# Transformer layer with banded attention, ternary feed-forward and post-layer normalisation

A Trainium2 kernel in raw Bass, and a series of changes to it. Each change is traced through the code, then its result is given.

The kernel takes 16 rows of 512 positions through windowed attention with 16 heads and a feed-forward network with ternary weights, each followed by layer normalisation. `steps` unrolls the first four and the last three passes around `eng.Fori(2, B - 2)`; every pass handles four quads of heads, and each quad walks a `SIDE` list into which `weave` sets twelve score units and twelve maximum units. PE writes scores to `PST`, scores for the maxima to `PMX` and, but for the weight totals, all other products to the shared banks `PG`; ACT takes exponentials and writes the high parts of split values, DVE takes maxima and statistics, Pool masks and fills constants, and SP issues the DMAs. Hand-written semaphores order everything: `s_stf` and `s_exp` pass score banks between PE and ACT, `bank_free` waits for the last reader of a shared bank, and `s_const` announces the constant tiles.

## The inputs

The reference program's inputs, by name, type and shape:

~~~text
L0_attn_x: float32 [16, 512, 256]
L0_attn_Wqkv: float32 [256, 768]
L0_attn_bqkv: float32 [768]
L0_attn_Wout: float32 [256, 256]
L0_attn_bout: float32 [256]
L0_ffn_W1: float32 [1024, 256]
L0_ffn_b1: float32 [1024]
L0_ffn_W2: float32 [256, 1024]
L0_ffn_b2: float32 [256]
~~~

## The kernel

This version passes the check below. Parts that the changes do not touch are left out, as marked.

~~~python
from contextlib import ExitStack
import concourse.bass as bass
from concourse import mybir
F32 = mybir.dt.float32
F32R = mybir.dt.float32r
ALU = mybir.AluOpType
ACT = mybir.ActivationFunctionType
P = 128
B, S, D = 16, 512, 256
H, DH, W = 16, 16, 128
FF = 1024
NB = S // W
KC = D // P
FC = FF // P
QUADS = H // 4
TB = S // P
EPS = 1e-5
SCALE = 1.0 / 16.0
MASKED = -1e30
CONSTANTS = 8
PCOL = {1: (0, 384, 0, 384), 2: (768, 384, 128, 384), 3: (1536, 512, 256, 256), 0: (1792, 512, 0, 256)}
PW = 2560
SIDE = [
    [("qk", 0), "nmt", "pva", "pvb", "ut", ("vp", 0), ("ot", 0), ("ot", 1), ("qk", 1), ("qk", 2), ("op", 0),
     ("op", 1)],
    [("ln1", 0), ("ln1", 1), ("ln1", 2), ("vp", 1), "nmt", ("ln1", 3), "pva", "pvb", ("x1", 0), ("x1", 1),
     ("x1", 2), ("x1", 3), ("qk", 3), ("x1t", 0), ("x1t", 1), "ut", ("f1", 0, 0)],
    [("f1", 0, 1), ("xs", 0), ("f1", 0, 2), ("f1", 0, 3), ("xs", 1), "pva", "nmt", "pvb", ("f2", 0), "ut",
     ("f1", 1, 0)],
    [("f1", 1, 1), "nmt", "xr", ("ln2", 0), ("ln2", 1), ("f1", 1, 2), "pva", "pvb", ("f1", 1, 3), "ut", ("f2", 1),
     ("ln2", 2), ("ln2", 3)],
]
COST = {"qk": (3072, 6), "vp": (3072, 12), "op": (3072, 12), "ut": (1024, 4), "ot": (1024, 4), "x1t": (1024, 4),
        "nmt": (256, 1), "f1": (2560, 10), "f2": (8192, 32), "pva": (3200, 2), "pvb": (3200, 2)}
UNITS = 12
BLOCKS = ((1,), (2,), (3, 0))
N_MAX = 3
SCORES_AT = (0.72, 0.88)
MAXIMA_AT = (0.36, 0.88)
LAG = {"ln1": 1, "ln2": 1, "qk": 1, "ot": 1, "x1t": 0, "f1": 0, "op": 1, "ut": 0, "f2": 1}
N_SHARED = 6 - N_MAX
USES_BANK = {"pva", "ut", "qk", "ot", "op", "vp", "x1t", "f1", "f2", "nmt"}
POST = {"ot", "op", "ln1", "x1", "x1t", "f1", "f2", "ln2"}
def name_of(step):
    return step if isinstance(step, str) else step[0]
def banks():
    out, n = {}, 0
    for v in range(QUADS):
        for step in SIDE[v]:
            if name_of(step) in USES_BANK:
                out[(v, step)] = n % N_SHARED
                n += 1
        out[(v, "pvb")] = out[(v, "pva")]
    return out
NEEDS = {"ot": "ut", "op": "ot", "f1": "x1t", "f2": "f1"}
def weave():
    out = []
    for v in range(QUADS):
        total = sum(COST.get(name_of(s), (0, 0))[0] for s in SIDE[v])
        units = [((i + SCORES_AT[0]) / UNITS * total * SCORES_AT[1], "scores", i) for i in range(UNITS)]
        units += [((i + MAXIMA_AT[0]) / UNITS * total * MAXIMA_AT[1], "max", i) for i in range(UNITS)]
        units.sort()
        at, slot = 0, []
        for s in SIDE[v]:
            cost, places = COST.get(name_of(s), (0, 0))
            slot.append([(int((pos - at) / cost * places), kind, i)
                         for pos, kind, i in units if cost and at <= pos < at + cost])
            at += cost
        out.append(slot)
    return out
BANK = banks()
WOVEN = weave()
def stages(at):
    if at is None:
        return True, True, True, True
    return 0 <= at < B, 1 <= at <= B, 0 <= at + 1 < B, 0 <= at + 2 < B
def row_of(v, step, at):
    attn, post, nxt, nxt2 = stages(at)
    name = name_of(step)
    if name in POST:
        return (-1, None) if post else None
    if name in ("qk", "vp"):
        return (1, None) if nxt else None
    if name == "xs":
        return (2, None) if nxt2 else None
    if name == "xr":
        return (0, None) if attn else None
    if name == "nmt":
        if v < 3:
            return (0, v + 1) if attn else None
        return (1, 0) if nxt else None
    if v == 0:
        return (-1, 3) if post else None
    return (0, v - 1) if attn else None
def max_quad(v, at):
    attn, _, nxt, _ = stages(at)
    if v < 2:
        return (0, v + 2) if attn else None
    return (1, v - 2) if nxt else None
def dve_order(v):
    out, late, maxima = [], [], 0
    def due(now):
        while late and late[0][0] <= now:
            out.append(("side", late.pop(0)[1]))
    for step, woven in zip(SIDE[v], WOVEN[v]):
# ... lines 106 to 115 left out
        due(maxima)
    due(UNITS + 100)
    return out
def steps(eng, step):
    for at in (-2, -1, 0, 1):
        step(at, at)
    with eng.Fori(2, B - 2) as b:
        step(b, None)
    for at in (B - 2, B - 1, B):
        step(at, at)
def in_register(eng, count):
    if isinstance(count, int):
        return count
    reg = eng.alloc_register()
    eng.reg_mov(reg, count)
    return eng.snap(reg)
def postln_layer(nc, xT, x, wqkv, bqk, bv, wout, bout, w1T, b1, w2T, b2, out):
    ctx = ExitStack()
    with ctx:
        def sb(name, shape, dt=F32):
            return ctx.enter_context(nc.sbuf_tensor(name, shape, dt))
        def sem(name):
            return ctx.enter_context(nc.semaphore(name))
        WQKV = [sb("wqkv_hi", [P, KC, 3 * D], F32R), sb("wqkv_lo", [P, KC, 3 * D], F32R)]
        WOUT = [sb("wout_hi", [P, KC, D], F32R), sb("wout_lo", [P, KC, D], F32R)]
        W1Q = sb("w1q", [P, KC, FF], F32R)
        W2Q = sb("w2q", [P, FC, D], F32R)
        B1 = sb("b1_rows", [2, FF], F32R)
        ONES2 = sb("ones_rows", [2, S // 2], F32R)
        BQK = sb("bqk", [P, 4])
        BV = sb("bv_cols", [P, KC])
        BOUT = sb("bout_rep", [P, D])
        B2 = sb("b2_rep", [P, D])
        IDN = sb("identity", [P, P])
        ONES = sb("ones", [P, P])
        BAND = sb("band", [P, 3 * W])
        XRAW = sb("x_raw", [P, KC, S])
        XT = [sb("xT_hi", [P, KC, S], F32R), sb("xT_lo", [P, KC, S], F32R)]
        QK = [[sb(f"qk{j}_hi", [P, S], F32R), sb(f"qk{j}_lo", [P, S], F32R)] for j in range(4)]
        SQ = sb("q_stack", [P, 8, S], F32R)
        SK = sb("k_stack", [P, 8, S], F32R)
        VN = sb("v_next", [P, TB, D])
        VAUG = sb("v_aug", [P, QUADS, TB, 4, 32])
        PR = sb("probs", [P, 2, 2, PW])
        U = sb("u", [P, S])
        RC = sb("recip", [P, TB * 4])
        ON = sb("o_norm", [P, TB, D])
        OT = [sb("oT_hi", [P, KC, S], F32R), sb("oT_lo", [P, KC, S], F32R)]
        Y = sb("y", [P, TB, D])
        X1 = sb("x1", [P, TB, D])
        X1T = [sb("x1T_hi", [P, KC, S], F32R), sb("x1T_lo", [P, KC, S], F32R)]
        HID = [sb("hid_hi", [P, FC, S // 2], F32R), sb("hid_lo", [P, FC, S // 2], F32R)]
        RMAX = sb("rmax", [P, 4, NB])
        NM = sb("neg_max", [P, 2, 4, NB])
        NMT = sb("neg_maxT", [8 * NB, 2, W], F32R)
        ST = sb("ln_stats", [P, TB, 6])
        MV1 = sb("ln1_mv", [P, TB, 2])
        MV2 = sb("ln2_mv", [P, TB, 2])
        VE = sb("var_eps", [P, TB])
        HALF = sb("minus_half", [P, TB])
        RS1 = sb("ln1_rstd", [P, TB])
        NEG1 = sb("ln1_neg_mean", [P, TB])
        NMR1 = sb("ln1_neg_mean_rstd", [P, TB])
        RS2 = sb("ln2_rstd", [P, TB])
        ABS = sb("abs_sums", [P, 3])
        THR = sb("thresholds", [P, 4])
        def bank(name):
            return ctx.enter_context(nc.psum_tensor(name, [P, 512], F32))
        PST = [bank("st_a"), bank("st_b")]
        PMX = [bank(f"mx{i}") for i in range(N_MAX)]
        PG = [bank(f"shared{n}") for n in range(N_SHARED)]
        FLAT = "p c n -> p (c n)"
        PRF = PR[:, 1].rearrange("p g w -> p (g w)")
        HALF_W = KC * FF // 2
        WQRAW = PRF[:, 0:KC * 3 * D].rearrange("p (c n) -> p c n", c=KC)
        WORAW = PRF[:, KC * 3 * D:KC * 4 * D].rearrange("p (c n) -> p c n", c=KC)
        W1RAW = [X1[:, :, :].rearrange(FLAT), ON[:, :, :].rearrange(FLAT)]
        W2AT = KC * 4 * D
        W2RAW = [PRF[:, W2AT + HALF_W * k:W2AT + HALF_W * (k + 1)] for k in range(2)]
        B1R = PRF[0:1, W2AT + 2 * HALF_W:W2AT + 2 * HALF_W + FF]
        QTMP = X1T[0][:, :, :].rearrange(FLAT)
        QUANTISED = [(1, 0), (1, 1), (0, 1), (0, 0)]
# ... lines 198 to 200 left out
        s_small = sem("bqk_bv_in")
        s_const = sem("constants")
        s_blank = sem("blank_constants")
        s_dconst = sem("threshold_steps")
# ... lines 205 to 267 left out
        def _(sp):
# ... lines 269 to 271 left out
            def more_weights():
                for k in range(2):
                    sp.dma_start(W1RAW[k], w1T[P * k:P * k + P]).then_inc(s_w1, 16)
                w2_place = PRF[:, W2AT:W2AT + 2 * HALF_W].rearrange("p (c n) -> p c n", c=FC)
                sp.dma_start(w2_place, w2T.rearrange("(c p) n -> p c n", p=P)).then_inc(s_w2, 16)
                sp.dma_start(WORAW, wout.rearrange("(c p) n -> p c n", p=P)).then_inc(s_wo, 16)
                sp.dma_start(B1R, b1[None, :]).then_inc(s_wo, 16)
                sp.dma_start(BOUT[:, :], bout[None, :].to_broadcast([P, D])).then_inc(s_b2, 16)
                sp.dma_start(B2[:, :], b2[None, :].to_broadcast([P, D])).then_inc(s_b2, 16)
            def stack(r, v, first):
                c, ih = v // 2, v % 2
                sp.wait_ge(s_qkh, 4 * r + 2 * c + 2)
                sp.wait_ge(s_qkl, 4 * r + 2 * c + 2)
                if not first:
                    sp.wait_ge(s_stf, 12 * (4 * r - 4 + v) + 12)
                half = slice(64 * ih, 64 * ih + 64)
                heads = slice(4 * ih, 4 * ih + 4)
                for dst, j, terms in ((SQ, 2 * c, (0, 1, 0)), (SK, 2 * c + 1, (0, 0, 1))):
                    for t, part in enumerate(terms):
                        rows = slice(64 * c + 16 * t, 64 * c + 16 * t + 16)
                        sp.dma_start(dst[rows, heads, :].bitcast(F32), QK[j][part][half, :].bitcast(F32)).then_inc(s_stk[v], 16)
            def step(b, at):
                attn, post, nxt, nxt2 = stages(at)
# ... lines 295 to 299 left out
                if at == -2:
                    more_weights()
                    sp.wait_ge(s_const, CONSTANTS)
                if at == 0:
                    sp.wait_ge(s_wsplit_l, 3)
                    sp.dma_start(B1[1:2, :].bitcast(F32), Y[0:1, :, :].rearrange("p t d -> p (t d)")) \
                        .then_inc(s_b1, 16)
                for v in range(QUADS):
# ... lines 308 to 321 left out
                    if q is not None:
# ... lines 323 to 325 left out
                        rows = SQ[64 * c + 48:64 * c + 50, 4 * ih:4 * ih + 4, :].bitcast(F32)
                        sp.dma_start(rows.rearrange("a g (n q) -> a (g n) q", n=NB), NMT[:, vq % 2].bitcast(F32)).then_inc(s_nmin[vq], 16)
                if post:
                    store(b, 1)
            def store(b, hf):
                sp.wait_ge(s_o, 4 * (b - 1) + 2 * hf + 2)
                sp.dma_start(out[bass.ds(b - 1, 1), 256 * hf:256 * hf + 256].rearrange("a (t p) d -> p (a t) d", p=P),
                             X1[:, 2 * hf:2 * hf + 2, :]).then_inc(s_od, 16)
# ... lines 334 to 336 left out
        def _(pe):
            pe.wait_ge(s_const, CONSTANTS)
            pe.wait_ge(s_wsplit_h, 1)
            pe.wait_ge(s_wsplit_l, 1)
            def weight_totals():
                pe.wait_ge(s_abs, 3)
                pe.matmul(PMX[0][:, 0:2], ONES[:, :], ABS[:, 0:2], start=True, stop=False)
                pe.matmul(PMX[0][:, 0:1], ONES[:, :], ABS[:, 2:3], start=False, stop=True).then_inc(s_gam, 1)
                pe.wait_ge(s_thr, 1)
            reader = [None] * N_SHARED
            def bank_free(n, b):
                if reader[n] is not None:
                    s, per_row, count, dr = reader[n]
                    pe.wait_ge(s, per_row * (b + dr) + count)
                return PG[n]
            def scores(b, v, i, at):
                g, u = i // 3, i % 3
                c, hd = v // 2, 4 * (v % 2) + g
                rows = slice(64 * c, 64 * c + 50)
                if i == 0:
                    pe.wait_ge(s_stk[v], 96 * b + 96)
                    pe.wait_ge(s_nmin[v], 16 * b + 16)
                if not (at == 0 and v == 0 and i < 2):
                    pe.wait_ge(s_exp, 12 * (4 * b + v) + i - 1)
                for m in BLOCKS[u]:
                    _, _, q0, n = PCOL[m]
                    col = n * (m == 0)
                    mm = pe.matmul(PST[i % 2][:, col:col + n], SK[rows, hd, W * m:W * m + W],
                                   SQ[rows, hd, q0:q0 + n], start=True, stop=True)
                mm.then_inc(s_stf, 1)
            def max_scores(r, v, i, first):
                g, u = i // 3, i % 3
                c, hd = v // 2, 4 * (v % 2) + g
                rows = slice(64 * c, 64 * c + 48)
                if i == 0:
                    pe.wait_ge(s_stk[v], 96 * r + 96)
                if not (first and v == 0 and i < N_MAX):
                    pe.wait_ge(s_mxr, 12 * (4 * r + v) + i - N_MAX + 1)
                for m in BLOCKS[u]:
                    _, _, k0, n = PCOL[m]
                    col = n * (m == 0)
                    mm = pe.matmul(PMX[i % N_MAX][:, col:col + n], SQ[rows, hd, W * m:W * m + W],
                                   SK[rows, hd, k0:k0 + n], start=True, stop=True)
                mm.then_inc(s_mxf, 1)
            def split3(ps, lhs, rhs, passed):
                terms = [(a, z, kc) for kc in range(KC) for a, z in ((0, 0), (1, 0), (0, 1))]
                for n, (a, z, kc) in enumerate(terms):
                    passed()
                    mm = pe.matmul(ps, lhs(a, kc), rhs(z, kc), start=(n == 0), stop=(n == len(terms) - 1))
                return mm
            def side_work(v, step, b, dr, vq, at, passed):
                name = name_of(step)
                r = b + dr
                first = at is not None and at + dr == 0
                G, n = None, BANK.get((v, step))
                if n is not None:
                    G = PG[n] if name == "pvb" else bank_free(n, b)
                if name == "pva" or name == "pvb":
                    q = 4 * r + vq
                    if name == "pva":
                        pe.wait_ge(s_mask, 2 * q + 2)
                        pe.wait_ge(s_va, q + 1)
                    for m in ((0, 1) if name == "pva" else (2, 3)):
                        passed()
                        col, pitch, q0, width = PCOL[m]
                        for g in range(4):
                            lo = col + pitch * (g % 2)
                            mm = pe.matmul(G[32 * g:32 * g + 32, q0:q0 + width], VAUG[:, vq, m, g, :],
                                           PR[:, vq % 2, g // 2, lo:lo + width], start=(m == 0), stop=(m == 3),
                                           skip_group_check=True)
                    if name == "pvb":
                        mm.then_inc(s_pvf, 1)
                        reader[n] = (s_u, 4, vq + 1, dr)
                elif name == "ut":
                    pe.wait_ge(s_u, 4 * r + vq + 1)
                    for t in range(TB):
                        passed()
                        mm = pe.transpose(G[:, P * t:P * t + P], U[:, P * t:P * t + P], IDN[:, :])
                    mm.then_inc(s_utf, 1)
                    reader[n] = (s_on, 4, vq + 1, dr)
                elif name == "nmt":
                    pe.wait_ge(s_nm, 4 * r + vq + 1)
                    pe.transpose(G[0:8 * NB, 0:W], NM[:, :, :, :].rearrange("p a g n -> p (a g n)"), IDN[:, :]) \
                        .then_inc(s_nmtf, 1)
                    reader[n] = (s_nmt, 4, vq + 1, dr)
                elif name == "qk":
                    j = step[1]
                    if j == 0:
                        pe.wait_ge(s_xh, 2 * r + 2)
                        pe.wait_ge(s_xl, r + 1)
                    cols = slice(P * j, P * j + P)
                    split3(G[:, :], lambda a, kc: WQKV[a][:, kc, cols], lambda z, kc: XT[z][:, kc, :], passed) \
                        .then_inc(s_qkf, 1)
                    reader[n] = (s_qkl, 4, j + 1, dr)
                elif name == "vp":
                    i = step[1]
                    for t in (2 * i, 2 * i + 1):
                        mm = split3(G[:, D * (t % 2):D * (t % 2) + D],
                                    lambda a, kc: XT[a][:, kc, P * t:P * t + P],
                                    lambda z, kc: WQKV[z][:, kc, 2 * D:3 * D], passed)
                    mm.then_inc(s_vf, 1)
                    reader[n] = (s_v, 2, i + 1, dr)
                elif name == "ot":
                    i = step[1]
                    pe.wait_ge(s_on, 4 * r + 4)
                    for t in range(TB):
                        passed()
                        mm = pe.transpose(G[:, P * t:P * t + P], ON[:, t, P * i:P * i + P], IDN[:, :])
                    mm.then_inc(s_otf, 1)
                    reader[n] = (s_otl, 2, i + 1, dr)
                elif name == "op":
# ... lines 448 to 453 left out
                    for t in (2 * i, 2 * i + 1):
                        mm = split3(G[:, D * (t % 2):D * (t % 2) + D],
                                    lambda a, kc: OT[a][:, kc, P * t:P * t + P],
                                    lambda z, kc: WOUT[z][:, kc, :], passed)
                    mm.then_inc(s_opf, 1)
                    reader[n] = (s_y, 2, i + 1, dr)
                elif name == "x1t":
                    i = step[1]
                    pe.wait_ge(s_x1, 4 * r + 4)
                    for t in range(TB):
                        passed()
                        mm = pe.transpose(G[:, P * t:P * t + P], X1[:, t, P * i:P * i + P], IDN[:, :])
                    mm.then_inc(s_x1tf, 1)
                    reader[n] = (s_x1l, 2, i + 1, dr)
                elif name == "f1":
# ... lines 469 to 475 left out
                    for k, f in enumerate((2 * p, 2 * p + 1)):
# ... lines 477 to 479 left out
                        for kc in range(KC):
                            for a in range(2):
                                passed()
                                mm = pe.matmul(ps, W1Q[:, kc, P * f:P * f + P],
                                               X1T[a][:, kc, 256 * hf:256 * hf + 256],
                                               start=False, stop=(kc == KC - 1 and a == 1))
                    mm.then_inc(s_f1f, 1)
                    reader[n] = (s_hl, 8, 4 * hf + p + 1, dr)
                elif name == "f2":
# ... lines 489 to 491 left out
                    for t in range(2):
                        for f in range(FC):
                            for a in range(2):
                                passed()
                                mm = pe.matmul(G[:, D * t:D * t + D], HID[a][:, f, P * t:P * t + P],
                                               W2Q[:, f, :], start=(f == 0 and a == 0),
                                               stop=(f == FC - 1 and a == 1))
                    mm.then_inc(s_f2f, 1)
                    reader[n] = (s_z, 2, hf + 1, dr)
            def step(b, at):
                attn = stages(at)[0]
                entry = list(reader)
                for v in range(QUADS):
# ... lines 505 to 507 left out
                    for step, woven in zip(SIDE[v], WOVEN[v]):
                        places = [0]
                        def units(until):
                            for place, kind, i in woven:
                                if places[0] <= place < until:
                                    if kind == "scores" and attn:
                                        scores(b, v, i, at)
                                    elif kind == "max" and q is not None:
                                        max_scores(b + q[0], q[1], i, at == -1)
                            places[0] = until
                        def passed():
                            units(places[0] + 1)
                        row = row_of(v, step, at)
                        if row is not None and name_of(step) in COST:
                            side_work(v, step, b, *row, at, passed)
                        units(1000)
                for n in range(N_SHARED):
                    if reader[n] is not None:
                        reader[n] = reader[n][:3] + (reader[n][3] - 1,)
# ... lines 527 to 529 left out
        def _(act):
            act.wait_ge(s_wq, 16)
            act.activation(WQKV[0][:, :, :], WQRAW, ACT.Identity).then_inc(s_wsplit_h, 1)
            def weight_sums(i):
                if i == 0:
                    act.wait_ge(s_w1, 32)
                    for k in range(2):
                        act.activation(W1Q[:, k, :], W1RAW[k], ACT.Abs, accum_out=ABS[:, 2 * k:2 * k + 1]) \
                            .then_inc(s_abs, 1)
                else:
                    act.wait_ge(s_w2, 16)
                    raw = PRF[:, W2AT:W2AT + 2 * HALF_W]
                    act.activation(W2Q[:, :, :].rearrange(FLAT), raw, ACT.Abs, accum_out=ABS[:, 1:2]).then_inc(s_abs, 1)
            def other_weights():
                act.wait_ge(s_wo, 32)
                act.activation(WOUT[0][:, :, :], WORAW, ACT.Identity).then_inc(s_wsplit_h, 1)
                act.activation(B1[0:1, :], B1R, ACT.Identity).then_inc(s_wsplit_h, 1)
            def exp(b, v, i, at):
                q = 4 * b + v
                g, u = i // 3, i % 3
                if i == 0 and not (at == 0 and v < 2):
                    act.wait_ge(s_pvf, q - 1)
                if at == 0 and v == 1 and i == 0:
                    act.wait_ge(s_wsplit_l, 3)
                    act.wait_ge(s_quant, 2)
                first, n = ((0, 384), (768, 384), (1536, 512))[u]
                lo = first + n * (g % 2)
                act.wait_ge(s_stf, 12 * q + i + 1)
                act.activation(PR[:, v % 2, g // 2, lo:lo + n], PST[i % 2][:, 0:n], ACT.Exp, scale=SCALE) \
                    .then_inc(s_exp, 1)
            def side_work(v, step, b, dr, vq, at):
                name = name_of(step)
                r = b + dr
                first = at is not None and at + dr == 0
                n = BANK.get((v, step))
                G = PG[n] if n is not None else None
                if name == "xs":
                    kc = step[1]
                    act.wait_ge(s_x, 16 * r + 16)
                    if not first:
                        act.wait_ge(s_qkf, 4 * r)
                        act.wait_ge(s_vf, 2 * r)
                    act.activation(XT[0][:, kc, :], XRAW[:, kc, :], ACT.Identity).then_inc(s_xh, 1)
                elif name == "qk":
                    j = step[1]
                    act.wait_ge(s_qkf, 4 * r + j + 1)
# ... lines 576 to 580 left out
                    act.activation(QK[j][0][:, :], G[:, :], ACT.Identity, bias=BQK[:, j:j + 1]) \
                        .then_inc(s_qkh, 1)
                elif name == "vp":
                    i = step[1]
                    act.wait_ge(s_vf, 2 * r + i + 1)
# ... lines 586 to 589 left out
                elif name == "nmt":
                    q = 4 * r + vq
                    act.wait_ge(s_nmtf, q + 1)
                    if not (first and vq < 2):
                        act.wait_ge(s_nmin[(vq + 2) % 4], 16 * r + (0 if vq < 2 else 16))
                    act.activation(NMT[:, vq % 2], G[0:8 * NB, 0:W], ACT.Identity).then_inc(s_nmt, 1)
                elif name == "pvb":
                    q = 4 * r + vq
# ... lines 598 to 607 left out
                elif name == "x1" and step[1] % 2 == 0:
# ... lines 609 to 612 left out
                    act.activation(X1[:, t, :], Y[:, t, :], ACT.Identity, bias=NMR1[:, t:t + 1],
                                   scale=RS1[:, t:t + 1]).then_inc(s_x1, 1)
                elif name == "x1t":
                    i = step[1]
# ... lines 617 to 619 left out
                    act.activation(X1T[0][:, i, :], G[:, :], ACT.Identity).then_inc(s_x1h, 1)
                elif name == "f1":
                    hf, p = step[1], step[2]
                    act.wait_ge(s_f1f, 8 * r + 4 * hf + p + 1)
# ... lines 624 to 627 left out
            def step(b, at):
                attn = stages(at)[0]
                for v in range(QUADS):
                    if at == -1 and v == 0:
                        weight_sums(0)
                    for k, (step, woven) in enumerate(zip(SIDE[v], WOVEN[v])):
                        if at == -1 and v == 0 and k == 1:
                            weight_sums(1)
                            other_weights()
                        for _, kind, i in woven:
                            if kind == "scores" and attn:
                                exp(b, v, i, at)
                        row = row_of(v, step, at)
                        if row is not None:
                            side_work(v, step, b, *row, at)
            steps(act, step)
        @block.vector
        def _(dve):
            dve.memset(ONES[:, :], 1.0).then_inc(s_const, 1)
            dve.memset(VAUG[:, :, :, :, :], 1.0).then_inc(s_const, 1)
            dve.wait_ge(s_wsplit_h, 1)
            dve.tensor_tensor(WQKV[1][:, :, :], WQRAW, WQKV[0][:, :, :].bitcast(F32), ALU.subtract) \
                .then_inc(s_wsplit_l, 1)
            def other_weights():
                dve.wait_ge(s_wsplit_h, 3)
                dve.tensor_tensor(WOUT[1][:, :, :], WORAW, WOUT[0][:, :, :].bitcast(F32), ALU.subtract) \
                    .then_inc(s_wsplit_l, 1)
                dve.tensor_tensor(Y[0:1, :, :].rearrange("p t d -> p (t d)"), B1R, B1[0:1, :].bitcast(F32),
                                  ALU.subtract).then_inc(s_wsplit_l, 1)
            def thresholds():
                dve.wait_ge(s_gam, 1)
                dve.tensor_scalar(THR[:, 0:2], PMX[0][:, 0:2], 1.0 / (D * FF), EPS, ALU.mult, ALU.add) \
                    .then_inc(s_dconst, 1)
                dve.wait_ge(s_dconst, 1)
                dve.tensor_scalar(THR[:, 2:4], THR[:, 0:2], -0.5, None, ALU.mult).then_inc(s_dconst, 1)
                dve.wait_ge(s_dconst, 2)
                dve.tensor_scalar(THR[:, 0:2], THR[:, 0:2], 0.5, None, ALU.mult).then_inc(s_thr, 1)
            def quantise(n):
                i, k = QUANTISED[n]
                raw = (W1RAW, W2RAW)[i][k]
                ternary = (W1Q, W2Q)[i][:, :, :].rearrange(FLAT)[:, HALF_W * k:HALF_W * (k + 1)]
                dve.wait_ge(s_thr, 1)
                if n > 0:
                    dve.wait_ge(s_quant, n)
                dve.tensor_scalar(QTMP, raw, THR[:, 2 + i:3 + i], None, ALU.is_lt).then_inc(s_dconst, 1)
                dve.wait_ge(s_dconst, 3 + n)
                dve.scalar_tensor_tensor(ternary, raw, THR[:, i:i + 1], QTMP.bitcast(F32), ALU.is_gt,
                                         ALU.subtract).then_inc(s_quant, 1)
            def row_max(r, v, i, first):
                g, u = i // 3, i % 3
                if i == 0 and not (first and v == 0):
                    count = in_register(dve, 4 * r + v)
                    dve.wait_ge(s_const, CONSTANTS)
                    dve.wait_ge(s_nm, count)
                count = in_register(dve, 12 * (4 * r + v) + i + 1)
                dve.wait_ge(s_const, CONSTANTS)
                dve.wait_ge(s_mxf, count)
                for m in BLOCKS[u]:
# ... lines 686 to 689 left out
                mx.then_inc(s_mxr, 1)
            def neg_max(r, v, first):
                q = 4 * r + v
                dve.wait_ge(s_mxr, 12 * q + 12)
                if not (first and v == 0):
                    dve.wait_ge(s_nmtf, q)
                dve.tensor_scalar(NM[:, 0].bitcast(F32R), RMAX[:, :, :], -1.0, None, ALU.mult) \
                    .then_inc(s_nmh, 1)
                dve.wait_ge(s_nmh, q + 1)
                dve.scalar_tensor_tensor(NM[:, 1], RMAX[:, :, :], -1.0, NM[:, 0], ALU.mult,
                                         ALU.subtract).then_inc(s_nm, 1)
            def side_work(v, step, b, dr, vq, at):
# ... lines 702 to 705 left out
                G = PG[n] if n is not None else None
# ... lines 707 to 743 left out
                elif name == "ln1":
# ... lines 745 to 750 left out
                    for t in {0: (), 3: (2, 3)}.get(t, (t - 1,)):
                        count = in_register(dve, 4 * r + 1 + t)
                        dve.wait_ge(s_const, CONSTANTS)
                        dve.wait_ge(s_st1, count)
                        dve.bn_aggr(MV1[:, t, :], ST[:, t, :]).then_inc(s_mv1, 1)
# ... lines 756 to 780 left out
                elif name == "ln2":
# ... lines 782 to 787 left out
                    for t in ((t - 1, t) if t % 2 else ()):
                        count = in_register(dve, 4 * r + 1 + t)
                        dve.wait_ge(s_const, CONSTANTS)
                        dve.wait_ge(s_st2, count)
                        dve.bn_aggr(MV2[:, t, :], ST[:, t, :]).then_inc(s_mv2, 1)
# ... lines 793 to 797 left out
            def step(b, at):
                for v in range(QUADS):
# ... lines 800 to 807 left out
                    for kind, what in dve_order(v):
                        if kind == "max":
                            if q is not None:
                                row_max(b + q[0], q[1], what, at == -1)
                                if what == UNITS - 1:
                                    neg_max(b + q[0], q[1], at == -1)
                        else:
                            row = row_of(v, what, at)
# ... lines 816 to 819 left out
        def _(pool):
            pool.memset(IDN[:, :], 0.0).then_inc(s_blank, 1)
            pool.memset(BAND[:, :], 0.0).then_inc(s_blank, 1)
            pool.wait_ge(s_blank, 2)
            pool.affine_select(out=IDN[:, :], in_=IDN[:, :], compare_op=ALU.not_equal, fill=1.0, base=0,
                               pattern=[[-1, P]], channel_multiplier=1).then_inc(s_const, 1)
            pool.affine_select(out=BAND[:, 0:W], in_=BAND[:, 0:W], compare_op=ALU.is_ge, fill=MASKED, base=0,
                               pattern=[[1, W]], channel_multiplier=-1).then_inc(s_const, 1)
            pool.affine_select(out=BAND[:, 2 * W:3 * W], in_=BAND[:, 2 * W:3 * W], compare_op=ALU.is_ge,
                               fill=MASKED, base=0, pattern=[[-1, W]], channel_multiplier=1) \
                .then_inc(s_const, 1)
            pool.memset(HALF[:, :], -0.5).then_inc(s_const, 1)
            pool.memset(ONES2[:, :].bitcast(F32), 1.0).then_inc(s_const, 1)
            pool.memset(SK[:, :, :].bitcast(F32), 1.0).then_inc(s_const, 1)
            pool.wait_ge(s_const, CONSTANTS)
            def mask(b, v, g):
                count = in_register(pool, 3 * (16 * b + 4 * v + g) + 3)
                pool.wait_ge(s_const, CONSTANTS)
                pool.wait_ge(s_exp, count)
                pr = PR[:, v % 2, g // 2, :]
                inner = pr[:, 0:1536].rearrange("p (m w) -> p m w", w=384)
                outer = pr[:, 1536:2560].rearrange("p (h w) -> p h w", w=512)
                for pr_before, n in ((inner[:, :, 0:W], 4), (outer[:, :, 0:W], 2)):
                    pool.affine_select(out=pr_before, in_=pr_before, compare_op=ALU.is_ge, fill=0.0, base=0,
                                       pattern=[[0, n], [1, W]], channel_multiplier=-1)
                for pr_after, n in ((inner[:, :, 2 * W:3 * W], 4), (outer[:, :, 3 * W:4 * W], 2)):
                    last = pool.affine_select(out=pr_after, in_=pr_after, compare_op=ALU.is_ge, fill=0.0, base=0,
                                              pattern=[[0, n], [-1, W]], channel_multiplier=1)
                last.then_inc(s_mask, 1)
            def v_in_place(r, v, first):
                count = in_register(pool, 4 * (r - 1) + v + 1)
                made = in_register(pool, 2 * r + 2)
                pool.wait_ge(s_const, CONSTANTS)
                pool.wait_ge(s_v, made)
                if not first:
                    pool.wait_ge(s_pvf, count)
                pool.tensor_copy(VAUG[:, v, :, :, 0:DH],
                                 VN[:, :, 64 * v:64 * v + 64].rearrange("p t (g d) -> p t g d", g=4)) \
                    .then_inc(s_va, 1)
            def side_work(v, step, b, dr, vq, at):
                name = name_of(step)
                r = b + dr
                first = at is not None and at + dr == 0
                if step == ("xs", 1) and not first:
                    pool.wait_ge(s_xh, 2 * r + 2)
                    pool.tensor_tensor(XT[1][:, :, :], XRAW[:, :, :], XT[0][:, :, :].bitcast(F32),
                                       ALU.subtract).then_inc(s_xl, 1)
                elif name == "xr":
                    pool.wait_ge(s_xr, 16 * r + 16)
                    if first:
                        pool.wait_ge(s_b2, 32)
                    pool.tensor_tensor(Y[:, :, :], Y[:, :, :], BOUT[:, None, :].to_broadcast([P, TB, D]),
                                       ALU.add).then_inc(s_xrb, 1)
                elif step == ("ln1", 3):
                    count = in_register(pool, 4 * r + 4)
                    pool.wait_ge(s_const, CONSTANTS)
                    pool.wait_ge(s_mv1, count)
                    pool.tensor_scalar(VE[:, :], MV1[:, :, 1], 1.0, EPS, ALU.mult, ALU.add).then_inc(s_ve, 1)
                    pool.wait_ge(s_ve, 3 * r + 1)
                    pool.tensor_tensor(RS1[:, :], VE[:, :], HALF[:, :], ALU.pow).then_inc(s_rs1, 1)
                    pool.tensor_scalar(NEG1[:, :], MV1[:, :, 0], -1.0, None, ALU.mult).then_inc(s_nmr, 1)
                    pool.wait_ge(s_rs1, r + 1)
                    pool.wait_ge(s_nmr, 2 * r + 1)
                    pool.tensor_tensor(NMR1[:, :], NEG1[:, :], RS1[:, :], ALU.mult).then_inc(s_nmr, 1)
                elif name == "x1t" and step[1] == 1:
                    pool.wait_ge(s_x1tf, 2 * r + 2)
                    pool.tensor_tensor(X1[:, :, :], X1[:, :, :], B2[:, None, :].to_broadcast([P, TB, D]),
                                       ALU.add).then_inc(s_x1b, 1)
                elif name == "ln2" and step[1] % 2 == 1:
                    hf = step[1] // 2
                    two = slice(2 * hf, 2 * hf + 2)
                    count = in_register(pool, 4 * r + 2 * hf + 2)
                    pool.wait_ge(s_const, CONSTANTS)
                    pool.wait_ge(s_mv2, count)
                    pool.tensor_scalar(VE[:, two], MV2[:, two, 1], 1.0, EPS, ALU.mult, ALU.add).then_inc(s_ve, 1)
                    pool.wait_ge(s_ve, 3 * r + 2 + hf)
                    pool.tensor_tensor(RS2[:, two], VE[:, two], HALF[:, two], ALU.pow).then_inc(s_rs2, 1)
                    if at == B:
                        return
                    count = in_register(pool, 2 * r + hf + 1)
                    pool.wait_ge(s_const, CONSTANTS)
                    pool.wait_ge(s_rs2, count)
                    for t in (2 * hf, 2 * hf + 1):
                        pool.tensor_scalar(X1[:, t, :], X1[:, t, :], MV2[:, t, 0:1], RS2[:, t:t + 1],
                                           ALU.subtract, ALU.mult).then_inc(s_o, 1)
            def step(b, at):
                attn = stages(at)[0]
                for v in range(QUADS):
                    if v == 0 and attn:
                        for vq in range(3):
                            v_in_place(b, vq, at == 0)
                    for step, woven in zip(SIDE[v], WOVEN[v]):
                        if attn:
                            for _, kind, i in woven:
                                if kind == "scores" and i in (5, 11):
                                    mask(b, v, i // 3)
                            if v == 0 and step == "ut":
                                v_in_place(b, 3, at == 0)
                        row = row_of(v, step, at)
                        if row is not None:
                            side_work(v, step, b, *row, at)
            steps(pool, step)
def kernel(L0_attn_x, L0_attn_Wqkv, L0_attn_bqkv, L0_attn_Wout, L0_attn_bout, L0_ffn_W1, L0_ffn_b1,
           L0_ffn_W2, L0_ffn_b2):
    import numpy as np
    from concourse import bacc
    from concourse.bass_utils import run_bass_kernel_spmd
    x = np.ascontiguousarray(L0_attn_x)
    wqkv = np.asarray(L0_attn_Wqkv)
# ... lines 929 to 944 left out
    aps = {n: nc.dram_tensor(f"in_{n}", a.shape, mybir.dt.from_np(a.dtype), kind="ExternalInput").ap()
           for n, a in arrays.items()}
    out = nc.dram_tensor("out", (B, S, D), F32, kind="ExternalOutput").ap()
# ... lines 948 to 951 left out
~~~

## The check

Each version is built for the chip and then run in the instruction-level simulator with its race detector on. The run must end, and the outputs must be finite and agree with the reference within bounds. A version can fail by a data race (a PSUM bank conflict among them), a semaphore race, a deadlock, NaN or inf, wrong values, a read of memory that it has not written, or a refusal by the build. The simulator fills memory that was never written with NaN and refuses most reads of bytes that still belong to an earlier tile.

## Change 1, to the kernel above

This one passes the check and is taken as given; some later changes start from it.

~~~diff
--- before.py
+++ after.py
@@ -17,7 +17,7 @@
 EPS = 1e-5
 SCALE = 1.0 / 16.0
 MASKED = -1e30
-CONSTANTS = 8
+CONSTANTS = 10
 PCOL = {1: (0, 384, 0, 384), 2: (768, 384, 128, 384), 3: (1536, 512, 256, 256), 0: (1792, 512, 0, 256)}
 PW = 2560
 SIDE = [
@@ -25,18 +25,18 @@
      ("op", 1)],
     [("ln1", 0), ("ln1", 1), ("ln1", 2), ("vp", 1), "nmt", ("ln1", 3), "pva", "pvb", ("x1", 0), ("x1", 1),
      ("x1", 2), ("x1", 3), ("qk", 3), ("x1t", 0), ("x1t", 1), "ut", ("f1", 0, 0)],
-    [("f1", 0, 1), ("xs", 0), ("f1", 0, 2), ("f1", 0, 3), ("xs", 1), "pva", "nmt", "pvb", ("f2", 0), "ut",
+    [("f1", 0, 1), ("xs", 0), ("f1", 0, 2), ("f1", 0, 3), ("xs", 1), "nmt", "pva", "pvb", ("f2", 0), "ut",
      ("f1", 1, 0)],
     [("f1", 1, 1), "nmt", "xr", ("ln2", 0), ("ln2", 1), ("f1", 1, 2), "pva", "pvb", ("f1", 1, 3), "ut", ("f2", 1),
      ("ln2", 2), ("ln2", 3)],
 ]
 COST = {"qk": (3072, 6), "vp": (3072, 12), "op": (3072, 12), "ut": (1024, 4), "ot": (1024, 4), "x1t": (1024, 4),
-        "nmt": (256, 1), "f1": (2560, 10), "f2": (8192, 32), "pva": (3200, 2), "pvb": (3200, 2)}
+        "nmt": (256, 1), "f1": (2560, 10), "f2": (8192, 32), "pva": (1300, 1), "pvb": (1300, 1)}
 UNITS = 12
 BLOCKS = ((1,), (2,), (3, 0))
 N_MAX = 3
-SCORES_AT = (0.72, 0.88)
-MAXIMA_AT = (0.36, 0.88)
+RUN = 2
+RUNS_AT = (0.5, 0.92)
 LAG = {"ln1": 1, "ln2": 1, "qk": 1, "ot": 1, "x1t": 0, "f1": 0, "op": 1, "ut": 0, "f2": 1}
 N_SHARED = 6 - N_MAX
 USES_BANK = {"pva", "ut", "qk", "ot", "op", "vp", "x1t", "f1", "f2", "nmt"}
@@ -57,9 +57,10 @@
     out = []
     for v in range(QUADS):
         total = sum(COST.get(name_of(s), (0, 0))[0] for s in SIDE[v])
-        units = [((i + SCORES_AT[0]) / UNITS * total * SCORES_AT[1], "scores", i) for i in range(UNITS)]
-        units += [((i + MAXIMA_AT[0]) / UNITS * total * MAXIMA_AT[1], "max", i) for i in range(UNITS)]
-        units.sort()
+        units = []
+        for i in range(UNITS):
+            pos = (i // RUN * RUN + RUNS_AT[0]) / UNITS * total * RUNS_AT[1]
+            units += [(pos, "scores", i), (pos, "max", i)]
         at, slot = 0, []
         for s in SIDE[v]:
             cost, places = COST.get(name_of(s), (0, 0))
@@ -140,8 +141,8 @@
         WOUT = [sb("wout_hi", [P, KC, D], F32R), sb("wout_lo", [P, KC, D], F32R)]
         W1Q = sb("w1q", [P, KC, FF], F32R)
         W2Q = sb("w2q", [P, FC, D], F32R)
-        B1 = sb("b1_rows", [2, FF], F32R)
-        ONES2 = sb("ones_rows", [2, S // 2], F32R)
+        B1 = sb("b1_rows", [P, FF], F32R)
+        ONES2 = sb("ones_rows", [P, S // 2], F32R)
         BQK = sb("bqk", [P, 4])
         BV = sb("bv_cols", [P, KC])
         BOUT = sb("bout_rep", [P, D])
@@ -166,7 +167,8 @@
         X1T = [sb("x1T_hi", [P, KC, S], F32R), sb("x1T_lo", [P, KC, S], F32R)]
         HID = [sb("hid_hi", [P, FC, S // 2], F32R), sb("hid_lo", [P, FC, S // 2], F32R)]
         RMAX = sb("rmax", [P, 4, NB])
-        NM = sb("neg_max", [P, 2, 4, NB])
+        NMW = sb("neg_max", [P, P])
+        NM = NMW[:, 0:8 * NB].rearrange("p (a g n) -> p a g n", a=2, g=4)
         NMT = sb("neg_maxT", [8 * NB, 2, W], F32R)
         ST = sb("ln_stats", [P, TB, 6])
         MV1 = sb("ln1_mv", [P, TB, 2])
@@ -397,7 +399,6 @@
                         pe.wait_ge(s_mask, 2 * q + 2)
                         pe.wait_ge(s_va, q + 1)
                     for m in ((0, 1) if name == "pva" else (2, 3)):
-                        passed()
                         col, pitch, q0, width = PCOL[m]
                         for g in range(4):
                             lo = col + pitch * (g % 2)
@@ -416,7 +417,7 @@
                     reader[n] = (s_on, 4, vq + 1, dr)
                 elif name == "nmt":
                     pe.wait_ge(s_nm, 4 * r + vq + 1)
-                    pe.transpose(G[0:8 * NB, 0:W], NM[:, :, :, :].rearrange("p a g n -> p (a g n)"), IDN[:, :]) \
+                    pe.transpose(G[:, 0:W], NMW[:, :], IDN[:, :]) \
                         .then_inc(s_nmtf, 1)
                     reader[n] = (s_nmt, 4, vq + 1, dr)
                 elif name == "qk":
@@ -542,6 +543,7 @@
                     act.activation(W2Q[:, :, :].rearrange(FLAT), raw, ACT.Abs, accum_out=ABS[:, 1:2]).then_inc(s_abs, 1)
             def other_weights():
                 act.wait_ge(s_wo, 32)
+                act.wait_ge(s_const, CONSTANTS)
                 act.activation(WOUT[0][:, :, :], WORAW, ACT.Identity).then_inc(s_wsplit_h, 1)
                 act.activation(B1[0:1, :], B1R, ACT.Identity).then_inc(s_wsplit_h, 1)
             def exp(b, v, i, at):
@@ -645,6 +647,7 @@
         def _(dve):
             dve.memset(ONES[:, :], 1.0).then_inc(s_const, 1)
             dve.memset(VAUG[:, :, :, :, :], 1.0).then_inc(s_const, 1)
+            dve.memset(NMW[:, :], 0.0).then_inc(s_const, 1)
             dve.wait_ge(s_wsplit_h, 1)
             dve.tensor_tensor(WQKV[1][:, :, :], WQRAW, WQKV[0][:, :, :].bitcast(F32), ALU.subtract) \
                 .then_inc(s_wsplit_l, 1)
@@ -830,6 +833,7 @@
                 .then_inc(s_const, 1)
             pool.memset(HALF[:, :], -0.5).then_inc(s_const, 1)
             pool.memset(ONES2[:, :].bitcast(F32), 1.0).then_inc(s_const, 1)
+            pool.memset(B1[:, :].bitcast(F32), 0.0).then_inc(s_const, 1)
             pool.memset(SK[:, :, :].bitcast(F32), 1.0).then_inc(s_const, 1)
             pool.wait_ge(s_const, CONSTANTS)
             def mask(b, v, g):
~~~

## Change 2, on top of change 1

This one passes the check and is taken as given; a later change starts from it.

~~~diff
--- before.py
+++ after.py
@@ -21,17 +21,17 @@
 PCOL = {1: (0, 384, 0, 384), 2: (768, 384, 128, 384), 3: (1536, 512, 256, 256), 0: (1792, 512, 0, 256)}
 PW = 2560
 SIDE = [
-    [("qk", 0), "nmt", "pva", "pvb", "ut", ("vp", 0), ("ot", 0), ("ot", 1), ("qk", 1), ("qk", 2), ("op", 0),
+    [("qk", 0), "nmt", "pva", "pvb", ("vp", 0), "ut", ("vp", 1), ("ot", 0), ("ot", 1), ("qk", 1), ("op", 0),
      ("op", 1)],
-    [("ln1", 0), ("ln1", 1), ("ln1", 2), ("vp", 1), "nmt", ("ln1", 3), "pva", "pvb", ("x1", 0), ("x1", 1),
-     ("x1", 2), ("x1", 3), ("qk", 3), ("x1t", 0), ("x1t", 1), "ut", ("f1", 0, 0)],
-    [("f1", 0, 1), ("xs", 0), ("f1", 0, 2), ("f1", 0, 3), ("xs", 1), "nmt", "pva", "pvb", ("f2", 0), "ut",
+    [("ln1", 0), ("ln1", 1), ("ln1", 2), ("qk", 2), "nmt", ("ln1", 3), "pva", "pvb", ("x1", 0), ("x1", 1),
+     ("x1", 2), ("x1", 3), "ut", ("x1t", 0), ("x1t", 1), ("qk", 3), ("f1", 0, 0)],
+    [("f1", 0, 1), ("xs", 0), "nmt", ("f1", 0, 2), ("xs", 1), ("f1", 0, 3), "pva", "pvb", ("f2", 0), "ut",
      ("f1", 1, 0)],
-    [("f1", 1, 1), "nmt", "xr", ("ln2", 0), ("ln2", 1), ("f1", 1, 2), "pva", "pvb", ("f1", 1, 3), "ut", ("f2", 1),
-     ("ln2", 2), ("ln2", 3)],
+    [("f1", 1, 1), "nmt", "xr", ("ln2", 0), ("ln2", 1), ("f1", 1, 2), ("f1", 1, 3), "pva", "pvb",
+     ("f2", 1), "ut", ("ln2", 2), ("ln2", 3)],
 ]
 COST = {"qk": (3072, 6), "vp": (3072, 12), "op": (3072, 12), "ut": (1024, 4), "ot": (1024, 4), "x1t": (1024, 4),
-        "nmt": (256, 1), "f1": (2560, 10), "f2": (8192, 32), "pva": (1300, 1), "pvb": (1300, 1)}
+        "nmt": (256, 1), "f1": (2560, 10), "f2": (8192, 32), "pva": (2200, 1), "pvb": (2200, 1)}
 UNITS = 12
 BLOCKS = ((1,), (2,), (3, 0))
 N_MAX = 3
@@ -543,7 +543,6 @@
                     act.activation(W2Q[:, :, :].rearrange(FLAT), raw, ACT.Abs, accum_out=ABS[:, 1:2]).then_inc(s_abs, 1)
             def other_weights():
                 act.wait_ge(s_wo, 32)
-                act.wait_ge(s_const, CONSTANTS)
                 act.activation(WOUT[0][:, :, :], WORAW, ACT.Identity).then_inc(s_wsplit_h, 1)
                 act.activation(B1[0:1, :], B1R, ACT.Identity).then_inc(s_wsplit_h, 1)
             def exp(b, v, i, at):
@@ -917,7 +916,7 @@
                             for _, kind, i in woven:
                                 if kind == "scores" and i in (5, 11):
                                     mask(b, v, i // 3)
-                            if v == 0 and step == "ut":
+                            if v == 0 and step == "pvb":
                                 v_in_place(b, 3, at == 0)
                         row = row_of(v, step, at)
                         if row is not None:
~~~

## Change 3, on top of change 1

This one passes the check and is taken as given; a later change starts from it.

~~~diff
--- before.py
+++ after.py
@@ -35,10 +35,11 @@
 UNITS = 12
 BLOCKS = ((1,), (2,), (3, 0))
 N_MAX = 3
-RUN = 2
+N_SCORE = 3
+RUN = 3
 RUNS_AT = (0.5, 0.92)
 LAG = {"ln1": 1, "ln2": 1, "qk": 1, "ot": 1, "x1t": 0, "f1": 0, "op": 1, "ut": 0, "f2": 1}
-N_SHARED = 6 - N_MAX
+N_SHARED = 8 - N_MAX - N_SCORE
 USES_BANK = {"pva", "ut", "qk", "ot", "op", "vp", "x1t", "f1", "f2", "nmt"}
 POST = {"ot", "op", "ln1", "x1", "x1t", "f1", "f2", "ln2"}
 def name_of(step):
@@ -183,7 +184,7 @@
         THR = sb("thresholds", [P, 4])
         def bank(name):
             return ctx.enter_context(nc.psum_tensor(name, [P, 512], F32))
-        PST = [bank("st_a"), bank("st_b")]
+        PST = [bank(f"st{i}") for i in range(N_SCORE)]
         PMX = [bank(f"mx{i}") for i in range(N_MAX)]
         PG = [bank(f"shared{n}") for n in range(N_SHARED)]
         FLAT = "p c n -> p (c n)"
@@ -358,12 +359,12 @@
                 if i == 0:
                     pe.wait_ge(s_stk[v], 96 * b + 96)
                     pe.wait_ge(s_nmin[v], 16 * b + 16)
-                if not (at == 0 and v == 0 and i < 2):
-                    pe.wait_ge(s_exp, 12 * (4 * b + v) + i - 1)
+                if not (at == 0 and v == 0 and i < N_SCORE):
+                    pe.wait_ge(s_exp, 12 * (4 * b + v) + i - N_SCORE + 1)
                 for m in BLOCKS[u]:
                     _, _, q0, n = PCOL[m]
                     col = n * (m == 0)
-                    mm = pe.matmul(PST[i % 2][:, col:col + n], SK[rows, hd, W * m:W * m + W],
+                    mm = pe.matmul(PST[i % N_SCORE][:, col:col + n], SK[rows, hd, W * m:W * m + W],
                                    SQ[rows, hd, q0:q0 + n], start=True, stop=True)
                 mm.then_inc(s_stf, 1)
             def max_scores(r, v, i, first):
@@ -557,7 +558,7 @@
                 first, n = ((0, 384), (768, 384), (1536, 512))[u]
                 lo = first + n * (g % 2)
                 act.wait_ge(s_stf, 12 * q + i + 1)
-                act.activation(PR[:, v % 2, g // 2, lo:lo + n], PST[i % 2][:, 0:n], ACT.Exp, scale=SCALE) \
+                act.activation(PR[:, v % 2, g // 2, lo:lo + n], PST[i % N_SCORE][:, 0:n], ACT.Exp, scale=SCALE) \
                     .then_inc(s_exp, 1)
             def side_work(v, step, b, dr, vq, at):
                 name = name_of(step)
~~~

## Change 4, on top of change 1

~~~diff
--- before.py
+++ after.py
@@ -17,7 +17,7 @@
 EPS = 1e-5
 SCALE = 1.0 / 16.0
 MASKED = -1e30
-CONSTANTS = 10
+CONSTANTS = 8
 PCOL = {1: (0, 384, 0, 384), 2: (768, 384, 128, 384), 3: (1536, 512, 256, 256), 0: (1792, 512, 0, 256)}
 PW = 2560
 SIDE = [
~~~

This change sets `CONSTANTS` to 8 in place of 10, while the memsets and selects that increment `s_const` remain as they were. Two things are to be checked: whether the zeros of `B1` land before `other_weights` writes `B1[0:1, :]`, and whether a wait for `CONSTANTS` implies that the ones in `SK` have landed before `stack` writes there.

In `other_weights`, `act.wait_ge(s_const, CONSTANTS)` stands before the activation into `B1[0:1, :]`, and it now asks for 8. DVE adds three increments, for `ONES`, `VAUG` and `NMW`. Pool adds seven, in this order: three `affine_select`s, `HALF`, `ONES2`, `B1`, `SK`. DVE's three and Pool's first five already make 8, and the fill of `B1` is the sixth on Pool. ACT may write row 0 while the zeros are still on their way.

The fill of `SK` is Pool's seventh. The count 8 contains it only when DVE has delivered one increment, and then `VAUG` and `NMW` are open instead. Pool's `pool.wait_ge(s_const, CONSTANTS)` directly after that fill can thus pass on different sets of instructions: a semaphore race. Its place in Pool's program is no substitute, since the GPSIMD page of the Trainium skill says that completion gates only what waits on an instruction's semaphore.

SP's wait at `at == -2` carries the same 8, and so does PE's first wait, which stands behind `s_qkh`, so `stack` can write `SK` before the ones land.

Verdict: it fails with a semaphore race.

Result: the version failed with a semaphore race.

~~~text
SemaphoreRace: Pool (I-7004) waits for semaphore $104 constants >= 8, which can be met by DVE (I-4975) (incremented it to 1), DVE (I-4976) (incremented it to 2), DVE (I-4977) (incremented it to 3), Pool (I-6990) (incremented it to 4), Pool (I-6993) (incremented it to 5), Pool (I-6996) (incremented it to 6), Pool (I-6999) (incremented it to 7), Pool (I-7000) (incremented it to 8) and also by DVE (I-4975) (incremented it to 1), Pool (I-6990) (incremented it to 4), Pool (I-6993) (incremented it to 5), Pool (I-6996) (incremented it to 6), Pool (I-6999) (incremented it to 7), Pool (I-7000) (incremented it to 8), Pool (I-7001) (incremented it to 9), Pool (I-7002) (incremented it to 10): on hardware the wait may pass after either.
~~~

## Change 5, on top of change 3

~~~diff
--- before.py
+++ after.py
@@ -359,8 +359,8 @@
                 if i == 0:
                     pe.wait_ge(s_stk[v], 96 * b + 96)
                     pe.wait_ge(s_nmin[v], 16 * b + 16)
-                if not (at == 0 and v == 0 and i < N_SCORE):
-                    pe.wait_ge(s_exp, 12 * (4 * b + v) + i - N_SCORE + 1)
+                if not (at == 0 and v == 0 and i < 2):
+                    pe.wait_ge(s_exp, 12 * (4 * b + v) + i - 1)
                 for m in BLOCKS[u]:
                     _, _, q0, n = PCOL[m]
                     col = n * (m == 0)
~~~

This change makes `scores` wait for the exponential two units back instead of three, and exempts two opening units instead of three, with three `PST` banks kept. Two things are to be checked: whether ACT can reach each awaited `exp` without work that PE issues after the wait, and whether the `s_exp` count covers the last read of `PST[i % N_SCORE]` before its reuse.

From i == 1 on, the count `12 * (4 * b + v) + i - 1` names every exponential of earlier quads and those of units 0 to i - 2. With `RUN = 3`, units 3j to 3j + 2 share one place, so `scores` of unit 3j + 2 waits for exponential 3j of its own run. PE has already issued that unit's scores, which `act.wait_ge(s_stf, 12 * q + i + 1)` needs. ACT issues a step's exponentials before the step's `side_work`, so ahead of exponential 3j stand only earlier units and earlier steps of the same `SIDE` order, whose PE part is issued. At i == 0, `s_pvf` asks for q - 1, the `pvb` of quad q - 2, issued one quad pass before. PE and ACT alone form no circle. Where those earlier steps wait on DVE, `LAG` holds DVE's side work, `ln1` and `ln2` apart, back by at most one maximum unit, and PE issues the maximum scores of unit 3j before the scores of unit 3j + 2.

Twelve units are a multiple of three, so `i % N_SCORE` keeps its cycle across quads, and the previous user of a bank is unit i - 3. The wait reaches unit i - 2 and so covers it; only `exp` increments `s_exp`, on the reading activation itself. In the first quad, units 0, 1 and 2 take three untouched banks.

Verdict: it passes the check.

Result: the version passed the check.

## Change 6, on top of change 2

~~~diff
--- before.py
+++ after.py
@@ -141,8 +141,8 @@
         WOUT = [sb("wout_hi", [P, KC, D], F32R), sb("wout_lo", [P, KC, D], F32R)]
         W1Q = sb("w1q", [P, KC, FF], F32R)
         W2Q = sb("w2q", [P, FC, D], F32R)
-        B1 = sb("b1_rows", [P, FF], F32R)
-        ONES2 = sb("ones_rows", [P, S // 2], F32R)
+        B1 = sb("b1_rows", [2, FF], F32R)
+        ONES2 = sb("ones_rows", [2, S // 2], F32R)
         BQK = sb("bqk", [P, 4])
         BV = sb("bv_cols", [P, KC])
         BOUT = sb("bout_rep", [P, D])
@@ -543,6 +543,7 @@
                     act.activation(W2Q[:, :, :].rearrange(FLAT), raw, ACT.Abs, accum_out=ABS[:, 1:2]).then_inc(s_abs, 1)
             def other_weights():
                 act.wait_ge(s_wo, 32)
+                act.wait_ge(s_const, CONSTANTS)
                 act.activation(WOUT[0][:, :, :], WORAW, ACT.Identity).then_inc(s_wsplit_h, 1)
                 act.activation(B1[0:1, :], B1R, ACT.Identity).then_inc(s_wsplit_h, 1)
             def exp(b, v, i, at):
~~~

This change returns `B1` and `ONES2` to two partitions and restores ACT's `s_const` wait in `other_weights`. Two things are to be checked: whether the bias matmul of `f1` contracts over rows that both two-row tiles hold and that are written before use, and whether the `B1` memset precedes the writes of `B1[0:1, :]` and `B1[1:2, :]`.

`B1` and `ONES2` shrink together to partitions 0 and 1. The memset of `ONES2[:, :]` fills both its rows and is counted in `s_const`, for which PE waits before its first instruction. Row 0 of `B1` comes from ACT and row 1 from SP's DMA. A matmul over these tiles contracts along partitions, so it adds high and low part; rows 2 to 127 of `B1` in the version it starts from held zeros and added nothing. No diff here touches that matmul, and the kernel above ran it with two-row tiles. ACT's row takes `s_wsplit_h` to 3, DVE then takes `s_wsplit_l` to 3, and ACT's exponentials of quad 1 at `at == 0` wait for that. PE follows `s_exp` past them before the first `f1`, at `at == 1`. The DMA of row 1 announces itself on `s_b1`.

The `B1` memset is one of ten `s_const` increments, three on DVE and seven on Pool, and `CONSTANTS` is 10, so the count requires every one. ACT waits for it before writing `B1[0:1, :]`, SP at `at == -2` before `B1[1:2, :]`. DVE's three precede its first wait and Pool's seven need only `s_blank`, so ACT cannot block the count.

Verdict: it passes the check.

Result: the version passed the check.
